# A change to a kernel

A Trainium2 kernel in raw Bass. Each change is traced through the code before it is run; then its result is given, and at the end why.

## The inputs

From the reference program:

~~~python
kernel_name = 'mk_adaln_ffn_d1_seqx_r4_ede8f9'
_drawn_inputs = setup_inputs
def setup_inputs(seed: int=0):
    np.random.seed(seed)
    _w = jnp.asarray
    def _rec_inputs():
        import jax
        import jax.numpy as jnp
        _rk = jax.random.key(seed)
        x = -0.000125 + 0.9999 * jax.random.normal(jax.random.fold_in(_rk, 1), (32, 256, 256), jnp.float32)
        _lenS = 256 - jax.random.randint(jax.random.fold_in(_rk, 7), (32,), 0, max(1, 256 // 4) + 1, jnp.int32)
        _lenS2 = 256 - jax.random.randint(jax.random.fold_in(_rk, 8), (32,), 0, max(1, 256 // 4) + 1, jnp.int32)
        cond_1024 = 0.00513981 + 1.0024 * jax.random.normal(jax.random.fold_in(_rk, 11), (32, 256), jnp.float32)
        return (x, cond_1024)
    x, cond_1024 = _rec_inputs()
    def _L0_cond_setup():
        import jax, jax.numpy as jnp
        import numpy as np
        IN_FEATURES = 256
        OUT_FEATURES = 256
        BATCH = 32
        SEQ = 256
        EPS = 1e-08
        key = jax.random.key(seed)
        k1, k2, k3 = jax.random.split(key, 3)
        Efou = jax.random.normal(k1, (BATCH, SEQ, IN_FEATURES), dtype=jnp.float32)
        y = jax.random.normal(k2, (BATCH, IN_FEATURES), dtype=jnp.float32)
        weight = jax.random.normal(k3, (IN_FEATURES, OUT_FEATURES), dtype=jnp.float32)
        return {'Efou': Efou, 'y': y, 'weight': weight}
    _L0_cond_all = _L0_cond_setup()
    _L0_cond_in = {k: v for k, v in _L0_cond_all.items() if k in ('weight',)}
    del _L0_cond_all
    def _L0_ffn_setup():
        import jax, jax.numpy as jnp
        import numpy as np
        B, S, D = (4, 512, 256)
        EXP = 4
        H = EXP * D
        E = 8
        TOP_K = 2
        key = jax.random.key(seed)
        ks = jax.random.split(key, 8)
        scale1 = 1.0 / np.sqrt(D)
        scale2 = 1.0 / np.sqrt(H)
        x = jax.random.normal(ks[0], (B, S, D), dtype=jnp.float32)
        W1 = jax.random.uniform(ks[1], (E, D, H), jnp.float32, -scale1, scale1)
        b1 = jax.random.uniform(ks[2], (E, H), jnp.float32, -scale1, scale1)
        W2 = jax.random.uniform(ks[3], (E, H, D), jnp.float32, -scale2, scale2)
        b2 = jax.random.uniform(ks[4], (E, D), jnp.float32, -scale2, scale2)
        Wr = jax.random.uniform(ks[5], (D, E), jnp.float32, -scale1, scale1)
        br = jax.random.uniform(ks[6], (E,), jnp.float32, -scale1, scale1)
        return {'input_emb': x, 'W1': W1, 'b1': b1, 'W2': W2, 'b2': b2, 'Wr': Wr, 'br': br}
    _L0_ffn_all = _L0_ffn_setup()
    _L0_ffn_in = {k: v for k, v in _L0_ffn_all.items() if k in ('W1', 'b1', 'W2', 'b2', 'Wr', 'br')}
    del _L0_ffn_all
    return {'x': x, 'cond_1024': cond_1024, 'L0_cond_weight': _L0_cond_in['weight'], 'L0_ffn_W1': _L0_ffn_in['W1'], 'L0_ffn_b1': _L0_ffn_in['b1'], 'L0_ffn_W2': _L0_ffn_in['W2'], 'L0_ffn_b2': _L0_ffn_in['b2'], 'L0_ffn_Wr': _L0_ffn_in['Wr'], 'L0_ffn_br': _L0_ffn_in['br']}
def setup_inputs(seed=0):
    import zlib
    import numpy as np
    out = dict(_drawn_inputs(seed))
    spreads = {}
    factors = {'L0_ffn_b1': 5.447, 'L0_ffn_b2': 4.419}
    for name, (base, spread) in spreads.items():
        noise = np.random.default_rng([zlib.crc32(name.encode()), seed]).standard_normal(out[name].shape)
        drawn = base * np.exp(spread * noise) if base else spread * noise
        out[name] = jnp.asarray(drawn.astype(out[name].dtype))
    for name, factor in factors.items():
        out[name] = (out[name] * factor).astype(out[name].dtype)
    return out
~~~

## The kernel

This version passes the check below. Parts that the changes do not touch are left out, as marked.

~~~python
import concourse.bass as bass
from concourse import mybir
from contextlib import ExitStack
def bass_adaln_moe_ffn(
    nc: bass.Bass,
    x: bass.AP,
    xT: bass.AP,
    condT: bass.AP,
    w: bass.AP,
    wT: bass.AP,
    wr: bass.AP,
    br: bass.AP,
# ... lines 13 to 17 left out
):
# ... lines 19 to 25 left out
    ds = bass.ds
    P = 128
    T, D = x.shape
    DC = D // P
    B = condT.shape[2]
    S = T // B
    ST = S // P
    NT = T // P
    E = br.shape[0]
    HC = b1.shape[2]
    NQ = experts.shape[1]
    CQ = HC // NQ
    QW = experts.shape[3]
    W1Q = DC * CQ * P
    TOPK = 2
    Q = (out.shape[0] - T) // P
    TB = Q * P
    UNITS = TOPK * T // P
    QB = 2
    TBT = QB * P
# ... lines 46 to 48 left out
    NSC = Q * NA + QB * (MAXB - NA)
# ... lines 50 to 55 left out
    LAG = 2
    LAG_WIDE = 3
    NHP = 3
    NHX = 4
    HP = 2
# ... lines 61 to 71 left out
    GT = U * ST
    NG = NT // GT
    HT = NT // 2
# ... lines 75 to 78 left out
    TG = P // JW
    NTG = NT // TG
    HG = NTG // 2
# ... lines 82 to 89 left out
    HPT = 3
# ... lines 91 to 102 left out
    with ctx:
        def sb(name, shape, dt, stack=ctx):
            return stack.enter_context(nc.sbuf_tensor(name, shape, dt))
        def sem(name):
            return ctx.enter_context(nc.semaphore(name))
# ... lines 108 to 117 left out
        b1_all = sb("b1_all", [P, E, HC], f32)
# ... lines 119 to 128 left out
        raw = [sb(f"raw{k}", [P, QW], f32) for k in range(NQ)]
# ... lines 130 to 132 left out
        w_parts = [sb(f"w_parts{k}", [P, 2, QW], f32r) for k in range(NQ // 2)]
# ... lines 134 to 158 left out
        before = sb("before", [P, P], bf16)
# ... lines 160 to 189 left out
        began = sb("began", [P, NQ], f32)
# ... lines 191 to 226 left out
        w_parts += [sb(f"w_parts{k}", [P, 2, QW], f32r, stage_b) for k in range(NQ // 2, NQ)]
        w_hi = [parts[:, 0, :] for parts in w_parts]
        w_lo = [parts[:, 1, :] for parts in w_parts]
        h = [sb(f"h{i}", [P, TB], f32, stage_b) for i in range(NHP)]
        h_hi = [sb(f"h_hi{i}", [P, TB], f32r, stage_b) for i in range(NHX)]
        h_lo = [sb(f"h_lo{i}", [P, TB], f32r, stage_b) for i in range(NHX)]
        z_hi = sb("z_hi", [P, DC, TB], f32r, stage_b)
        z_lo = sb("z_lo", [P, DC, TB], f32r, stage_b)
# ... lines 235 to 246 left out
        def x_slot(j):
            if j % NXS < U // XG:
                return x_buf[:, j % NXS]
            return raw[2 + j % NXS - U // XG][:].rearrange("p (c s) -> p c s", c=DC)
        psum = ctx.enter_context(nc.psum_tensor("psum", [P, 8, 512], f32))
        bank = [psum[:, i, :] for i in range(8)]
# ... lines 253 to 279 left out
        h_ps = [bank[i] for i in range(HPT)]
        y_ps = [bank[NHP + q] for q in range(Q)]
        zt_ps = [bank[NHP + Q + c] for c in range(DC)]
        zt_last = [bank[NHP - 1 + c][:, 0:P] for c in range(DC)]
# ... lines 284 to 329 left out
        s_negrow = sem("s_negrow")
        s_away = sem("s_away")
        s_rowhot = sem("s_rowhot")
        s_rowhot2 = sem("s_rowhot2")
        s_expert_bias = sem("s_expert_bias")
        s_part = sem("s_part")
        s_psb = sem("s_psb")
        s_tab = sem("s_tab")
        s_dec = sem("s_dec")
        s_early = sem("s_early")
        s_blocks = sem("s_blocks")
        s_idx_early = sem("s_idx_early")
        s_idx = sem("s_idx")
        s_raw = [sem(f"s_raw{k}") for k in range(NQ)]
        s_whi = sem("s_whi")
        s_wlo = sem("s_wlo")
        s_idxg = sem("s_idxg")
        s_idxp = sem("s_idxp")
        s_get = sem("s_get")
        s_first = [sem(f"s_first{q}") for q in range(Q)]
        s_hhi_act = sem("s_hhi_act")
        s_put = sem("s_put")
        s_zt = sem("s_zt")
        s_zhi = sem("s_zhi")
        s_zlo = sem("s_zlo")
        s_zt_part = sem("s_zt_part")
        s_zhi_part = sem("s_zhi_part")
        s_zlo_part = sem("s_zlo_part")
        s_rnext = sem("s_rnext")
        s_rcur = sem("s_rcur")
        s_b2r = sem("s_b2r")
        s_h1 = sem("s_h1")
        s_relu = sem("s_relu")
        s_hhi = sem("s_hhi")
        s_hlo = sem("s_hlo")
        s_h2 = sem("s_h2")
        s_rows_done = sem("s_rows_done")
# ... lines 367 to 372 stand in the diff
        N_BIAS = 2
        N_EARLY = 2
        N_BLOCKS = 5
        def back(c, n=NHP):
            return n if c >= n else c + 1 + (HC - 1 - c) % n
        def tiles_of(b, tail):
            return QB * b + MOVED if tail else Q * b
        def by_tile(a):
            return a.rearrange("p e n -> p n e")
        def last_of(eng):
            eng.wait_ge(s_blocks, N_BLOCKS)
            return eng.value_load(n_blocks[0:1, 1:2], min_val=NB_MIN - 1 - NA, max_val=MAXB - 1 - NA) + NA
        def row_hot_at(g):
            if g < HG:
                return early_row_hot[g][:]
            return row_hot[(LATE_DVE + LATE_ACT).index(g)][:]
        def is_early(b):
            return isinstance(b, int) and b < N1
        def row_of(b):
            return z_row[b % 2] if is_early(b) else z_row[0]
        def y_at(b):
            if isinstance(b, int) and b == NA - 1:
                return y_other
            return y[b % 2] if isinstance(b, int) and b < N1 - 1 else y[0]
        def rows_here(eng, b, tail=False):
            if tail:
                eng.wait_ge(s_get, b * (16 * QB) + 16 * (QB + MOVED - QB))
            elif isinstance(b, int) and b == 0:
                for q in range(Q):
                    eng.wait_ge(s_first[q], 16)
            else:
                eng.wait_ge(s_get, b * (16 * Q))
        def act_hi(b, c, tail=False):
            if tail:
                return c in TAIL_HI
            return isinstance(b, int) and b < N1 - 1 and c in ACT_HI
        def two_sums(b, tail):
# ... lines 410 to 414 left out
        def expert_of(eng, b):
# ... lines 416 to 420 left out
            return eng.value_load(block_expert[0:1, ds(b, 1)], min_val=0, max_val=E - 1)
        def segment_of(eng, b):
            if is_early(b):
                return eng.value_load(early_expert[0:1, b:b + 1], min_val=0, max_val=E - 1)
            return eng.value_load(block_segment[0:1, ds(b, 1)], min_val=0, max_val=NSEG - 1)
        block = ctx.enter_context(nc.Block())
        @block.sync
        def _(sp):
# ... lines 429 to 439 left out
            def store_z(g):
                sp.wait_ge(s_pick, (g + 1) * N_PICK)
                sp.dma_start(z_rows[ds(g * GT * P, GT * P), :].rearrange("(n p) z -> p n z", p=P),
                             z_of_group[g]).then_inc(s_zst[g], 16)
            def load_weights(e, k):
                sp.dma_start(raw[k][:], experts[e, k]).then_inc(s_raw[k], 16)
# ... lines 446 to 479 left out
            sp.dma_start(b1_all[:], b1).then_inc(s_expert_bias, 16)
# ... lines 481 to 491 left out
            for g in range(1, NSEG):
# ... lines 493 to 495 left out
                for k in range(NQ):
                    sp.wait_ge(s_raw[k], g * 16)
                    sp.wait_ge(s_wlo, b * NQ + k + 1)
# ... lines 499 to 501 left out
            for k in range(NQ):
                sp.wait_ge(s_raw[k], NSEG * 16)
        @block.gpsimd
        def _(pool):
# ... lines 506 to 535 left out
            def x_lo_of(b):
                pool.wait_ge(s_xhi, b + 1)
                pool.tensor_tensor(out=x_lo[b % NX][:], in0=x_s[b % NS][:], in1=x_hi[b % NX][:].bitcast(f32),
                                   op=ALU.subtract).then_inc(s_xlo, 1)
# ... lines 540 to 573 left out
            def gather(b, tail=False):
                tiles = QB if tail else Q
                pool.tensor_copy(idx_get[:, 0:tiles], idx_all[:, ds(tiles_of(b, tail), tiles)]).then_inc(s_idxg, 1)
# ... lines 577 to 596 left out
            def scatter_add(b, tail=False):
                tiles = QB if tail else Q
                pool.tensor_copy(idx_put[:, 0:tiles], idx_all[:, ds(tiles_of(b, tail), tiles)]).then_inc(s_idxp, 1)
# ... lines 600 to 648 left out
            pool.tensor_copy(idx_last[:, 0:QB], idx_all[:, ds(tiles_of(last, True), QB)]).then_inc(s_idx_last, 1)
# ... lines 650 to 656 left out
        def _(act):
# ... lines 658 to 695 left out
            def aways(n, r, g, half):
                if half == 0 and n >= 1:
                    act.wait_ge(s_rowhot2, n)
                for t in range(half * TG // 2, (half + 1) * TG // 2):
                    for k in range(TOPK):
                        act.activation(away[:, t, k, :], iota_row[:], ACT.Abs,
                                       bias=neg_row[:, k, (g - r * HG) * TG + t:(g - r * HG) * TG + t + 1]
                                       ).then_inc(s_away, 1)
            def row_hot_of(n):
                act.wait_ge(s_part, HG)
                act.wait_ge(s_away, (n + 1) * TG * TOPK)
                act.activation(row_hot_at(LATE_ACT[n]), away[:], ACT.Relu, bias=ones[:, 0:1],
# ... lines 708 to 715 left out
            def col_of_of(r, o, a):
                act.wait_ge(s_column, 2 * r + o + 1)
                tiles = slice(0, NT if r else HT)
                act.activation(col_of[:, tiles, a, :, o], by_tile(column[o][:, :, tiles]), ACT.Copy,
                               bias=float(o)).then_inc(s_colof, 1)
            def weights_hi(b, k, seg, fresh):
                act.wait_ge(s_raw[k], seg * 16 + 16)
                if not fresh:
                    act.wait_ge(s_h2, (b - 1) * HC + (k + 1) * CQ)
                act.activation(w_hi[k][:], raw[k][:], ACT.Copy).then_inc(s_whi, 1)
            def z_hi_of(b, fresh, width=TB):
                act.wait_ge(s_zt, b + 1)
                if not fresh:
                    act.wait_ge(s_h1, b * HC)
                for c in range(DC):
                    act.activation(z_hi[:, c, 0:width], zt_ps[c][:, 0:width], ACT.Copy).then_inc(s_zhi, 1)
            COPIES = ((0, 4), (0, 6), (1, 0), (1, 4))
            def copy_x(i):
                rows = T // INIT
                act.dma_start(out[ds(i * rows, rows), :], x[ds(i * rows, rows), :]).then_inc(s_init[i * 2 // INIT], 16)
            def second_half(b, c):
# ... lines 737 to 743 left out
                if (b, c) in ((3, 6), (5, 0)):
                    g = 2 if b == 3 else 3
                    act.wait_ge(s_latepick, N_PICK)
                    act.dma_start(z_rows[ds(g * GT * P, GT * P), :].rearrange("(n p) z -> p n z", p=P),
                                  z_of_group[g]).then_inc(s_zst[g], 16)
                if (b, c) == (5, 6):
                    act.wait_ge(s_negrow, 2)
                    aways(0, 1, LATE_ACT[0], 0)
                if (b, c) == (5, 7):
                    aways(0, 1, LATE_ACT[0], 1)
                if b in (6, 7) and c == 4:
                    hot_scaled(1, b - 6)
                if (b, c) == (6, 3):
                    row_hot_of(0)
                if (b, c) == (6, 6):
                    aways(1, 1, LATE_ACT[1], 0)
                if (b, c) == (6, 7):
                    aways(1, 1, LATE_ACT[1], 1)
                if (b, c) == (7, 3):
                    row_hot_of(1)
                if (b, c) == (7, 6):
                    aways(2, 1, LATE_ACT[2], 0)
                if (b, c) == (7, 7):
                    aways(2, 1, LATE_ACT[2], 1)
                if (b, c) == (8, 3):
                    row_hot_of(2)
                if b in (8, 9) and c == 4:
                    for g in range(BG):
                        partial_of(HG + (b - 8) * BG + g)
                if b == 9 and c in (6, 7):
                    col_of_of(1, 0, c - 6)
                if b == 10 and c in (3, 4):
                    col_of_of(1, 1, c - 3)
            def block_of_act(b, fresh, tail=False, final=False, known=None):
                wide = tail or is_early(b)
                width, n_h = (TBT, HPT) if tail else (TB, HP)
                if known is None:
                    e = expert_of(act, b)
                    seg = segment_of(act, b)
                    if not final:
# ... lines 784 to 790 stand in the diff
                    if act_hi(b, c, tail):
                        act.wait_ge(s_h2, b * HC + c + 1 - NHX)
                        act.activation(h_hi[c % NHX][:, 0:width], h_ps[c % n_h][:, 0:width], ACT.Relu,
                                       bias=b1_all[:, ds(e, 1), c]).then_inc(s_hhi_act, 1)
                    act.activation(h[c % NHP][:, 0:width], h_ps[c % n_h][:, 0:width], ACT.Relu,
                                   bias=b1_all[:, ds(e, 1), c]).then_inc(s_relu, 1)
                    if c == 0 and isinstance(b, int) and b < N1:
                        weights_hi(b, 2, seg, fresh)
                    if c == 1 and tail:
                        weights_hi(b, 3, seg, fresh)
                    if c == (2 if tail else 1):
                        act.wait_ge(s_rcur, b + 1)
                        for q in range(QB if tail else Q):
                            act.activation(b2_r[:, q, :], b2_all[:, ds(e, 1), :].rearrange("p a d -> p (a d)"),
                                           ACT.Copy, scale=r_cur[:, q:q + 1]).then_inc(s_b2r, 1)
                    if c == 2 and not tail:
                        weights_hi(b, 3, seg, fresh)
                    if c == (5 if wide else 4) and not final:
                        weights_hi(b + 1, 0, seg_next, False)
                    if c == 5 and not wide:
# ... lines 811 to 818 stand in the diff
                if not (isinstance(b, int) and b < N1 - 1):
                    weights_hi(b + 1, 2, seg_next, False)
            for b in range(HB, HB + NS - 1):
                act.wait_ge(s_zps, b - NS + 1)
                x_s_of(b)
            for b in range(HB, B - NZ):
                z_copy(b)
                if b in AT_SCALED:
                    hot_scaled(0, AT_SCALED.index(b))
                if b == AT_PARTS:
                    for g in range(BG):
                        partial_of(g)
                if b == AT_COLUMN:
                    break
                act.wait_ge(s_zps, b)
                x_s_of(b + NS - 1)
                if b == HB:
                    exps(1)
            for a in range(2):
                col_of_of(0, 0, a)
            for g in range(BG, HG):
                partial_of(g)
            x_s_of(B - 1)
            act.wait_ge(s_early, N_EARLY)
            seg_first = segment_of(act, 0)
            weights_hi(0, 0, seg_first, True)
            weights_hi(0, 1, seg_first, True)
            z_copy(B - 3)
            z_copy(B - 2)
            seg_second = segment_of(act, 1)
            act.wait_ge(s_bias, N_BIAS * 16)
            act.wait_ge(s_expert_bias, 2 * 16)
            act.wait_ge(s_zt_part, 1)
            for c in range(DC):
                act.activation(z_hi[:, c, 0:FIRST_ROWS], zt_ps[c][:, 0:FIRST_ROWS], ACT.Copy).then_inc(s_zhi_part, 1)
            act.wait_ge(s_zt, 1)
            for c in range(DC):
                act.activation(z_hi[:, c, FIRST_ROWS:TB], zt_last[c], ACT.Copy).then_inc(s_zhi, 1)
# ... lines 857 to 866 left out
        def _(dve):
# ... lines 868 to 877 left out
            def w_m_lo(u):
                for c in range(DC):
                    dve.tensor_tensor(out=w_m[u][:, 1, c, 0:D], in0=w_sb[:, c, :],
                                      in1=w_m[u][:, 0, c, 0:D].bitcast(f32), op=ALU.subtract).then_inc(s_w, 1)
# ... lines 882 to 905 left out
            for c in range(DC):
# ... lines 907 to 909 left out
                dve.tensor_tensor(out=m_all[:, 1, c, :], in0=m_ps[c][:, 0:HB * E],
                                  in1=m_all[:, 0, c, :].bitcast(f32), op=ALU.subtract).then_inc(s_w, 1)
# ... lines 912 to 928 left out
            def pick_step(n, g):
                if g < 2:
                    width, tiles, zs = GT, slice(g * GT, (g + 1) * GT), z_of_group[g]
                    tie, rest, prefer_g = tie_ps, rest_ps, prefer_ps
                    counted, base = s_pick, g * N_PICK
                else:
                    width, tiles, zs = HT, slice(HT, NT), z_all[:]
                    tie, rest = tie_late[:], rest_late[:]
                    counted, base = s_latepick, 0
                logit_g, expo_g = logit[:, 0:width], expo[:, 0:width]
# ... lines 939 to 941 left out
                prefer_all = prefer[:].unsqueeze(1).to_broadcast([P, width, E])
                def over_e(a):
                    return a[:, 0:width].unsqueeze(2).to_broadcast([P, width, E])
                if n == 1:
# ... lines 946 to 951 left out
                    bias = bias_ps if g < 2 else br_rep[:].unsqueeze(1).to_broadcast([P, width, E])
                    ins = dve.tensor_tensor(out=rest, in0=scores, in1=bias, op=ALU.add)
                else:
                    dve.wait_ge(counted, base + n - 1)
                if n == 2:
                    ins = dve.tensor_reduce(top[:, 0:width], rest, AX.X, ALU.max)
                if n == 3:
                    ins = dve.tensor_tensor(out=logit_g, in0=rest, in1=over_e(top), op=ALU.subtract)
# ... lines 960 to 963 left out
                if n == 5:
                    ins = dve.tensor_reduce(best[:, 0:width], tie, AX.X, ALU.max)
# ... lines 966 to 970 left out
                if n == 8:
                    ins = dve.tensor_reduce(top2[:, 0:width], rest, AX.X, ALU.max)
# ... lines 973 to 976 left out
                if n == 11:
                    ins = dve.tensor_reduce(best2[:, 0:width], rest, AX.X, ALU.max)
# ... lines 979 to 987 left out
                if n == 15:
                    ins = dve.tensor_reduce(total2[:, 0:width], rest, AX.X, ALU.add)
                if n == 16:
                    ins = dve.reciprocal(inv2[:, 0:width], total2[:, 0:width])
# ... lines 992 to 1002 left out
            def position(n, r):
# ... lines 1004 to 1013 left out
                if n == 2:
                    signal(dve.tensor_tensor(out=ahead[:] if r else ahead_ps, in0=incl[r][:], in1=total_ps,
                                             op=ALU.subtract), s_place)
# ... lines 1017 to 1032 left out
                if n == 9:
                    dve.scalar_tensor_tensor(out=neg_row[:], in0=over[:, 0], scalar=float(P), in1=place[:],
                                             op0=ALU.mult, op1=ALU.subtract).then_inc(s_negrow, 1)
# ... lines 1036 to 1055 left out
            def full_blocks(n):
# ... lines 1057 to 1068 left out
                if n == 5:
                    signal(dve.tensor_tensor(out=full_from[:], in0=ends[:, 0:E], in1=full_ps, op=ALU.subtract), s_block)
# ... lines 1071 to 1078 left out
            def early_experts():
                for k in range(NQ):
                    dve.memset(began[:, k:k + 1], 0.0).then_inc(s_wlo, 1)
# ... lines 1082 to 1155 left out
            def second_half(n):
# ... lines 1157 to 1193 left out
                if n == 36:
                    last(s_block)
                    dve.tensor_tensor(out=late_e[:], in0=nb_e[:], in1=full_e[:], op=ALU.subtract).then_inc(s_block, 1)
# ... lines 1197 to 1207 left out
                if n == 37:
                    last(s_block)
                    dve.tensor_tensor_scan(given_to[:], ones[:, 0:E], give[:], 0.0, ALU.mult, ALU.add).then_inc(s_block, 1)
                    signal(dve.tensor_tensor(out=late_e[:], in0=late_e[:], in1=give[:], op=ALU.subtract), s_block)
# ... lines 1212 to 1228 left out
                if n == 39:
                    last(s_block)
                    signal(dve.tensor_tensor(out=late_e[:], in0=ends[:, E:2 * E], in1=ends[:, E - 1:2 * E - 1],
                                             op=ALU.subtract), s_block)
# ... lines 1233 to 1236 left out
                    dve.tensor_tensor(out=jump[:], in0=ends[:, E - 1:2 * E - 1], in1=ends[:, 0:E],
                                      op=ALU.subtract).then_inc(s_block, 1)
# ... lines 1239 to 1245 left out
                if n == 40:
# ... lines 1247 to 1256 left out
                    signal(dve.scalar_tensor_tensor(out=begin[:], in0=ends[:, 2 * E - 1:NSEG - 1], scalar=float(QB), in1=whole_q[:],
                                                    op0=ALU.mult, op1=ALU.subtract), s_block)
# ... lines 1259 to 1262 left out
                    signal(dve.scalar_tensor_tensor(out=jump_tail[:], in0=jump_tail[:], scalar=float(MOVED), in1=jump[:],
                                                    op0=ALU.add, op1=ALU.subtract), s_block)
# ... lines 1265 to 1288 left out
                if n == 54:
                    last(s_block)
                    dve.tensor_scalar(block_segment[:], ended[:], float(NSEG - 1), None, ALU.min).then_inc(s_blocks, 1)
                    dve.wait_ge(s_blocks, 4)
                    dve.tensor_single_scalar(block_expert[:], block_segment[:], E - 1, op=ALU.bitwise_and).then_inc(s_blocks, 1)
                if n == 56:
                    dve.wait_ge(s_colps, 2)
                    step(dve.tensor_copy(col_j[:], col_ps[:]), s_colj)
                if 57 <= n <= 60:
                    some = slice((n - 57) * BG, (n - 56) * BG)
                    dve.tensor_tensor(out=col_hot[:, some, :],
                                      in0=iota_col[:].unsqueeze(1).to_broadcast([P, BG, NSC]),
                                      in1=col_j[:, some].unsqueeze(2).to_broadcast([P, BG, NSC]),
                                      op=ALU.is_equal).then_inc(s_colhot, 1)
                if n == 61:
                    dve.wait_ge(s_tab, 2)
                    signal(dve.scalar_tensor_tensor(out=free_id[:], in0=table_ps, scalar=0.0, in1=spare[:, 0:NSC],
                                                    op0=ALU.is_equal, op1=ALU.mult), s_block)
                if n == 62:
                    last(s_block)
                    dve.scalar_tensor_tensor(out=idx_all[:, 0:NSC], in0=free_id[:], scalar=-1.0, in1=table_ps,
                                             op0=ALU.add, op1=ALU.add).then_inc(s_idx, 1)
                    dve.tensor_scalar(idx_all[:, NSC:NSC + Q], spare[:, NSC:NSC + Q], -1.0, None, ALU.add).then_inc(s_idx, 1)
            TURN = ({2: (1, 2), 4: (3,), 5: (4, 5)},
                    {2: (6, 7, 8), 4: (9, 10), 5: (11, 12)},
                    {2: (13,), 4: (14, 15), 5: (16, 17)},
                    {2: (18, 19), 4: (20, 21), 5: (22, 23)},
                    {2: (24, 25, 26), 4: (27,), 5: (28,), 6: (29,)},
                    {2: (30,), 4: (34, 35), 5: (31,)},
                    {2: (32,), 4: (33,), 5: (36, 37)},
                    {2: (38,), 4: (39,), 5: (40,)},
                    {2: (41, 42), 4: (43,), 5: (44, 45)},
                    {2: (46, 47), 4: (48,), 5: (49, 50)},
                    {2: (51,), 4: (52,), 5: (53,), 6: (54,)},
                    {2: (56, 57), 4: (58,), 5: (59, 60)},
                    {2: (61, 62)})
            def weights_lo(b, k):
# ... lines 1326 to 1331 stand in the diff
                    dve.tensor_tensor(out=z_lo[:, c, 0:width], in0=zt_ps[c][:, 0:width], in1=z_hi[:, c, 0:width].bitcast(f32),
                                      op=ALU.subtract).then_inc(s_zlo, 1)
            def take_weights(b, fresh, tail=False, known=None):
                tiles = QB if tail else Q
                e = expert_of(dve, b) if known is None else known
                rows_here(dve, b, tail)
                if not fresh:
                    dve.wait_ge(s_rcur, b)
                dve.tensor_copy(r_next[:, 0:tiles],
                                row_of(b)[:, 0:tiles, ds(e + D, 1)].rearrange("p q a -> p (q a)")).then_inc(s_rnext, 1)
            def y_of(b, counted=s_y, tail=False):
                tiles = QB if tail else Q
                dve.wait_ge(s_b2r, tiles_of(b + 1, tail))
                if tail and isinstance(b, int) and b == NA:
                    dve.wait_ge(s_put, NA * (16 * Q))
                elif tail:
                    dve.wait_ge(s_put, b * (16 * QB) + 16 * (Q + MOVED))
                else:
                    dve.wait_ge(s_put, (b if isinstance(b, int) and b < N1 - 1 else b + 1) * (16 * Q))
                def low_sum(q):
                    dve.scalar_tensor_tensor(out=b2_r[:, q, :], in0=y_ps[q][:, D:2 * D], scalar=r_cur[:, q:q + 1],
                                             in1=b2_r[:, q, :], op0=ALU.mult, op1=ALU.add).then_inc(s_low_sum, 1)
                def whole_sum(q):
                    dve.scalar_tensor_tensor(out=y_at(b)[:, q, :], in0=y_ps[q][:, 0:D], scalar=r_cur[:, q:q + 1],
                                             in1=b2_r[:, q, :], op0=ALU.mult, op1=ALU.add).then_inc(counted, 1)
                two = two_sums(b, tail)
                for q in range(tiles):
                    if q < tiles - 1:
                        dve.wait_ge(s_rows_done, b * (tiles - 1) + q + 1 + (NA * (Q - QB) if tail else 0))
                    else:
                        dve.wait_ge(s_h2, (b + 1) * HC)
                    if not two:
                        whole_sum(q)
                        continue
                    low_sum(q)
                    if q >= 1:
                        dve.wait_ge(s_low_sum, (b - N1 + 1) * Q + q)
                        whole_sum(q - 1)
                if two:
                    dve.wait_ge(s_low_sum, (b - N1 + 2) * Q)
                    whole_sum(tiles - 1)
            def weights_of_block(b, fresh, tail=False):
                dve.wait_ge(s_rnext, b + 1)
                if not fresh:
                    dve.wait_ge(s_y, tiles_of(b, tail))
                dve.tensor_copy(r_cur[:], r_next[:]).then_inc(s_rcur, 1)
            def block_of_dve(b, fresh, tail=False, final=False):
                width = TBT if tail else TB
                wide = tail or is_early(b)
                after_tail = tail and not (isinstance(b, int) and b == NA)
                if after_tail:
                    given = sum(c in TAIL_HI for c in (HC - 2, HC - 1))
                else:
                    given = sum(act_hi(b - 1, c) for c in (HC - 2, HC - 1)) if isinstance(b, int) and b >= 1 else 0
                if not fresh:
                    y_of(b - 1, s_y, after_tail)
# ... lines 1388 to 1393 stand in the diff
                    if act_hi(b, c, tail):
                        dve.wait_ge(s_hhi_act, hhi_act(b, c, tail))
                        given += 1
                    else:
                        dve.tensor_copy(h_hi[i][:, 0:width], h[c % NHP][:, 0:width]).then_inc(s_hhi, 1 + given)
                        given = 0
# ... lines 1400 to 1408 stand in the diff
                    if c == (6 if wide else 4) and not final:
                        weights_lo(b + 1, 0)
                    if c == 5 and not wide:
                        weights_lo(b + 1, 1)
# ... lines 1413 to 1420 stand in the diff
            e_first = expert_of(dve, 0)
            dve.wait_ge(s_first[0], 16)
            weights_lo(0, 0)
            weights_lo(0, 1)
            for c in range(DC):
                dve.wait_ge(s_zhi_part, c + 1)
                dve.tensor_tensor(out=z_lo[:, c, 0:FIRST_ROWS], in0=zt_ps[c][:, 0:FIRST_ROWS],
                                  in1=z_hi[:, c, 0:FIRST_ROWS].bitcast(f32), op=ALU.subtract).then_inc(s_zlo_part, 1)
            for c in range(DC):
                dve.wait_ge(s_zhi, c + 1)
                dve.tensor_tensor(out=z_lo[:, c, FIRST_ROWS:TB], in0=zt_last[c],
                                  in1=z_hi[:, c, FIRST_ROWS:TB].bitcast(f32), op=ALU.subtract).then_inc(s_zlo, 1)
            take_weights(0, True, known=e_first)
            for b in range(N1):
                block_of_dve(b, b == 0)
            with dve.Fori(N1, NA) as b:
                block_of_dve(b, False)
            block_of_dve(NA, False, True)
            block_of_dve(NA + 1, False, True)
            last_block = last_of(dve)
            with dve.Fori(NA + 2, last_block) as b:
                block_of_dve(b, False, True)
            block_of_dve(last_block, False, True, True)
            y_of(last_block, s_y_last, True)
            dve.wait_ge(s_put, last_block * (16 * QB) + 16 * (Q + MOVED + QB))
            dve.tensor_copy(r_cur[:], r_next[:]).then_inc(s_rcur, 1)
        @block.tensor
        def _(pe):
            pe.wait_ge(s_ys, 3)
            for oc in range(DC):
                for c in range(DC):
                    ins = pe.matmul(d_ps[:, oc * B:(oc + 1) * B], w2_sb[:, c, oc * P:(oc + 1) * P], ys2[:, c, :],
                                    start=(c == 0), stop=(c == DC - 1))
            ins.then_inc(s_sum, 1)
            pe.wait_ge(s_const, N_CONST)
            pe.wait_ge(s_d, 5)
            for c in range(DC):
# ... lines 1458 to 1530 left out
            def table(r):
                groups, width = (NTG, NSC) if r else (HG, NSC1)
                pe.wait_ge(s_colhot, 1 + 4 * r)
                for g in range(groups):
                    pe.wait_ge(s_psb, g + 1)
                    ins = pe.matmul(table_ps[:, 0:width], partial[:, g * P:(g + 1) * P], (col_hot if r else col_hot_early)[:, g, :],
# ... lines 1537 to 1554 left out
            pe.wait_ge(s_whi, 1)
# ... lines 1556 to 1560 left out
                    pe.wait_ge(s_hot2, 2 * TOPK)
                    for g in range(HG, HG + BG):
                        parts(1, g)
                if (b, c) == (8, 6):
                    for g in range(HG + BG, NTG):
                        parts(1, g)
                if (b, c) == (10, 6):
                    pe.wait_ge(s_psb, NTG)
                    columns(1)
                if (b, c) == (11, 7):
                    table(1)
            def transpose_tile(b, q, c):
                return pe.transpose(zt_ps[c][:, q * P:(q + 1) * P].bitcast(f32r),
                                    row_of(b)[:, q, c * P:(c + 1) * P].bitcast(f32r), ident_r[:])
            def transpose_z(b, tail=False):
                rows_here(pe, b, tail)
                for c in range(DC):
                    for q in range(QB if tail else Q):
                        ins = transpose_tile(b, q, c)
                ins.then_inc(s_zt, 1)
            def w1(part, c, dc):
                o = dc * CQ * P + (c % CQ) * P
                return part[c // CQ][:, o:o + P]
            def w2(part, c):
                o = W1Q + (c % CQ) * D
                return part[c // CQ][:, o:o + D]
            def first_product(b, c, fresh, tail):
                width, n_h = (TBT, HPT) if tail else (TB, HP)
                if c % CQ == 0:
                    pe.wait_ge(s_wlo, (b + 1) * NQ + c // CQ + 1)
                if not (fresh and c < HP):
                    pe.wait_ge(s_relu, b * HC + c + 1 - (back(c, HPT) if tail else HP))
                hp = h_ps[c % n_h][:, 0:width]
                for dc in range(DC):
                    if c == 0:
                        pe.wait_ge(s_zlo, b * DC + dc + 1)
                    pe.matmul(hp, w1(w_hi, c, dc), z_hi[:, dc, 0:width], start=(dc == 0), stop=False)
# ... lines 1598 to 1603 stand in the diff
                yp = y_ps[q][:, 0:D]
                if two:
                    o = W1Q + (c % CQ) * D
                    both = y_ps[q][:, 0:2 * D].rearrange("p (k d) -> p k d", k=2)
                    if c == 0:
                        pe.matmul(both, hi, w_parts[c // CQ][:, :, o:o + D], start=True, stop=False)
                        return pe.matmul(yp, lo, w2(w_hi, c), start=False, stop=False)
                    pe.matmul(yp, lo, w2(w_hi, c), start=False, stop=False)
                    return pe.matmul(both, hi, w_parts[c // CQ][:, :, o:o + D], start=False, stop=(c == HC - 1))
                pe.matmul(yp, hi, w2(w_hi, c), start=(c == 0), stop=False)
                pe.matmul(yp, hi, w2(w_lo, c), start=False, stop=False)
                return pe.matmul(yp, lo, w2(w_hi, c), start=False, stop=(c == HC - 1))
            def second_product(b, c, fresh, tail):
                tiles = QB if tail else Q
                pe.wait_ge(s_hlo, b * HC + c + 1)
                if c == 0 and fresh:
                    pe.wait_ge(s_zcopy, B - HB)
                if c == 0 and not fresh:
                    pe.wait_ge(s_y, tiles_of(b, tail))
                for q in range(tiles):
                    ins = rows_of_product(c, q, two_sums(b, tail))
                    if c == HC - 1 and q < tiles - 1:
                        ins.then_inc(s_rows_done, 1)
                ins.then_inc(s_h2, 1)
# ... lines 1628 to 1634 stand in the diff
                        elif c == HC - 1:
                            ins.then_inc(s_rows_done, 1)
            def block_of_pe(b, fresh, tail=False, final=False, at_rows=4):
                lag = LAG_WIDE if tail or is_early(b) else LAG
# ... lines 1639 to 1646 stand in the diff
                if final:
                    last_products(b, lag)
                    return
                for c in range(HC - lag, HC):
                    second_product(b, c, fresh, tail)
            pe.wait_ge(s_first[0], 16)
            project_plain(B - 1, range(1))
            pe.wait_ge(s_zcopy, B - HB - 1)
            for q in range(Q - 1):
                pe.wait_ge(s_first[q], 16)
                for c in range(DC):
                    ins = transpose_tile(0, q, c)
            ins.then_inc(s_zt_part, 1)
            pe.wait_ge(s_first[Q - 1], 16)
            for c in range(DC):
                ins = pe.transpose(zt_last[c].bitcast(f32r), row_of(0)[:, Q - 1, c * P:(c + 1) * P].bitcast(f32r),
                                   ident_r[:])
            ins.then_inc(s_zt, 1)
            project_plain(B - 1, range(1, ST))
            for b in range(N1):
                block_of_pe(b, b == 0)
            with pe.Fori(N1, NA) as b:
                block_of_pe(b, False)
            last = last_of(pe)
            block_of_pe(NA, False, True)
            block_of_pe(NA + 1, False, True, at_rows=6)
            with pe.Fori(NA + 2, last) as b:
                block_of_pe(b, False, True)
            block_of_pe(last, False, True, True)
def kernel(**inputs):
    import numpy as _np
    import concourse.bacc as _bacc
    from concourse import mybir as _mybir
    from concourse.bass_utils import run_bass_kernel_spmd as _run
    P = 128
    Q = 3
    a = {k: _np.asarray(v) for k, v in inputs.items()}
    x = a["x"]
    B, S, D = x.shape
    w = a["L0_cond_weight"]
    W1, W2 = a["L0_ffn_W1"], a["L0_ffn_W2"]
    E, _, H = W1.shape
    HC, DC, NQ = H // P, D // P, 4
    q1 = W1.reshape(E, DC, P, NQ, H // NQ).transpose(0, 3, 2, 1, 4).reshape(E, NQ, P, -1)
    q2 = W2.reshape(E, NQ, HC // NQ, P, D).transpose(0, 1, 3, 2, 4).reshape(E, NQ, P, -1)
    arrays = {
# ... lines 1693 to 1700 left out
        "b1": a["L0_ffn_b1"].reshape(E, HC, P).transpose(2, 0, 1),
        "b2": a["L0_ffn_b2"],
    }
    NT = B * S // P
# ... lines 1705 to 1716 left out
~~~

## The check

Each version is built for the chip and then run in the instruction-level simulator with its race detector on. The run must end, and the outputs must be finite and agree with the reference within bounds. A version can fail by a data race, a semaphore race, a deadlock, NaN or inf, wrong values, a read of memory that it has not written, or a refusal by the build. The simulator fills memory that was never written with NaN and refuses most reads of bytes that still belong to an earlier tile.

## Change 1, to the kernel above

~~~diff
--- before.py
+++ after.py
@@ -367,6 +367,11 @@
         s_low_sum = sem("s_low_sum")
         s_idx_last = sem("s_idx_last")
         s_y_last = sem("s_y_last")
+        s_wlo_first = sem("s_wlo_first")
+        s_h1_tile = sem("s_h1_tile")
+        s_hhi_tile = sem("s_hhi_tile")
+        s_relu_tile = sem("s_relu_tile")
+        s_hlo_tile = sem("s_hlo_tile")
         s_y = sem("s_y")
         N_CONST = 20
         N_FOLD = 2
@@ -784,7 +789,23 @@
                         seg_next = segment_of(act, b + 1)
                 else:
                     e, seg, seg_next = known
+                def first_tile_of_last(c):
+                    act.wait_ge(s_h1_tile, 1)
+                    act.wait_ge(s_hlo, b * HC + c + 1 - back(c))
+                    act.wait_ge(s_h2, b * HC + c + 1 - NHX)
+                    act.activation(h_hi[c % NHX][:, 0:P], h_ps[c % n_h][:, 0:P], ACT.Relu,
+                                   bias=b1_all[:, ds(e, 1), c]).then_inc(s_hhi_tile, 1)
+                    act.activation(h[c % NHP][:, 0:P], h_ps[c % n_h][:, 0:P], ACT.Relu,
+                                   bias=b1_all[:, ds(e, 1), c]).then_inc(s_relu_tile, 1)
+                    act.wait_ge(s_h1_tile, 2)
+                    act.activation(h_hi[c % NHX][:, P:width], h_ps[c % n_h][:, P:width], ACT.Relu,
+                                   bias=b1_all[:, ds(e, 1), c]).then_inc(s_hhi_tile, 1)
+                    act.activation(h[c % NHP][:, P:width], h_ps[c % n_h][:, P:width], ACT.Relu,
+                                   bias=b1_all[:, ds(e, 1), c]).then_inc(s_relu_tile, 1)
                 for c in range(HC):
+                    if final and c == HC - 1:
+                        first_tile_of_last(c)
+                        return
                     act.wait_ge(s_h1, b * HC + c + 1)
                     if not (fresh and c < NHP):
                         act.wait_ge(s_hlo, b * HC + c + 1 - back(c))
@@ -811,8 +832,6 @@
                         weights_hi(b + 1, 1, seg_next, False)
                     if is_early(b):
                         second_half(b, c)
-                if final:
-                    return
                 z_hi_of(b + 1, False, width)
                 if wide:
                     weights_hi(b + 1, 1, seg_next, False)
@@ -1326,6 +1345,13 @@
                 dve.wait_ge(s_whi, b * NQ + k + 1)
                 dve.tensor_tensor(out=w_lo[k][:], in0=raw[k][:], in1=w_hi[k][:].bitcast(f32),
                                   op=ALU.subtract).then_inc(s_wlo, 1)
+            def w1_lo(b, k):
+                dve.wait_ge(s_whi, b * NQ + k + 1)
+                dve.tensor_tensor(out=w_lo[k][:, 0:W1Q], in0=raw[k][:, 0:W1Q], in1=w_hi[k][:, 0:W1Q].bitcast(f32),
+                                  op=ALU.subtract).then_inc(s_wlo_first, 1)
+            def w2_lo(k):
+                dve.tensor_tensor(out=w_lo[k][:, W1Q:], in0=raw[k][:, W1Q:], in1=w_hi[k][:, W1Q:].bitcast(f32),
+                                  op=ALU.subtract).then_inc(s_wlo, 1)
             def z_lo_of(b, width=TB):
                 for c in range(DC):
                     dve.wait_ge(s_zhi, b * DC + c + 1)
@@ -1388,6 +1414,17 @@
                 weights_of_block(b, fresh, tail)
                 for c in range(HC):
                     i = c % NHX
+                    if final and c == HC - 1:
+                        dve.wait_ge(s_relu_tile, 1)
+                        dve.wait_ge(s_hhi_tile, 1)
+                        dve.wait_ge(s_h2, b * HC + c + 1 - NHX)
+                        dve.tensor_tensor(out=h_lo[i][:, 0:P], in0=h[c % NHP][:, 0:P], in1=h_hi[i][:, 0:P].bitcast(f32),
+                                          op=ALU.subtract).then_inc(s_hlo_tile, 1)
+                        dve.wait_ge(s_relu_tile, 2)
+                        dve.wait_ge(s_hhi_tile, 2)
+                        dve.tensor_tensor(out=h_lo[i][:, P:width], in0=h[c % NHP][:, P:width],
+                                          in1=h_hi[i][:, P:width].bitcast(f32), op=ALU.subtract).then_inc(s_hlo_tile, 1)
+                        return
                     dve.wait_ge(s_relu, b * HC + c + 1)
                     if not (fresh and c < NHX):
                         dve.wait_ge(s_h2, b * HC + c + 1 - NHX)
@@ -1400,9 +1437,13 @@
                         dve.wait_ge(s_hhi, b * HC + c + 1)
                     dve.tensor_tensor(out=h_lo[i][:, 0:width], in0=h[c % NHP][:, 0:width], in1=h_hi[i][:, 0:width].bitcast(f32),
                                       op=ALU.subtract).then_inc(s_hlo, 1)
-                    if c == (0 if tail else 1):
+                    if final and c in (0, 2):
+                        w1_lo(b, 2 + c // 2)
+                    elif final and c in (1, 3):
+                        w2_lo(2 + c // 2)
+                    if c == (0 if tail else 1) and not final:
                         weights_lo(b, 2)
-                    if c == (2 if tail else 3):
+                    if c == (2 if tail else 3) and not final:
                         weights_lo(b, 3)
                     if c == (4 if fresh else 3) and not final:
                         take_weights(b + 1, False, tail)
@@ -1413,8 +1454,6 @@
                     if isinstance(b, int) and b < len(TURN):
                         for n in TURN[b].get(c, ()):
                             second_half(n)
-                if final:
-                    return
                 z_lo_of(b + 1, width)
                 if wide:
                     weights_lo(b + 1, 1)
@@ -1598,6 +1637,22 @@
                     pe.matmul(hp, w1(w_hi, c, dc), z_lo[:, dc, 0:width], start=False, stop=False)
                     ins = pe.matmul(hp, w1(w_lo, c, dc), z_hi[:, dc, 0:width], start=False, stop=(dc == DC - 1))
                 ins.then_inc(s_h1, 1)
+            def first_product_of_last(b, c):
+                if c // CQ >= 2 and c % CQ == 0:
+                    pe.wait_ge(s_wlo_first, c // CQ - 1)
+                elif c % CQ == 0:
+                    pe.wait_ge(s_wlo, (b + 1) * NQ + c // CQ + 1)
+                pe.wait_ge(s_relu, b * HC + c + 1 - back(c, HPT))
+                by_tiles = ((0, P), (P, TBT)) if c == HC - 1 else ((0, TBT),)
+                for lo, hi in by_tiles:
+                    hp = h_ps[c % HPT][:, lo:hi]
+                    for dc in range(DC):
+                        if c == 0:
+                            pe.wait_ge(s_zlo, b * DC + dc + 1)
+                        pe.matmul(hp, w1(w_hi, c, dc), z_hi[:, dc, lo:hi], start=(dc == 0), stop=False)
+                        pe.matmul(hp, w1(w_hi, c, dc), z_lo[:, dc, lo:hi], start=False, stop=False)
+                        ins = pe.matmul(hp, w1(w_lo, c, dc), z_hi[:, dc, lo:hi], start=False, stop=(dc == DC - 1))
+                    ins.then_inc(s_h1_tile if c == HC - 1 else s_h1, 1)
             def rows_of_product(c, q, two=False):
                 hi = h_hi[c % NHX][:, q * P:(q + 1) * P]
                 lo = h_lo[c % NHX][:, q * P:(q + 1) * P]
@@ -1628,7 +1683,12 @@
             def last_products(b, lag):
                 for q in range(QB):
                     for c in range(HC - lag, HC):
-                        pe.wait_ge(s_hlo, b * HC + c + 1)
+                        if c % CQ == 0:
+                            pe.wait_ge(s_wlo, (b + 1) * NQ + c // CQ + 1)
+                        if c == HC - 1:
+                            pe.wait_ge(s_hlo_tile, q + 1)
+                        else:
+                            pe.wait_ge(s_hlo, b * HC + c + 1)
                         ins = rows_of_product(c, q)
                         if q == QB - 1:
                             ins.then_inc(s_h2, 1)
@@ -1639,8 +1699,13 @@
                 for c in range(HC):
                     if c == (4 if fresh else at_rows if tail else 2) and not final:
                         transpose_z(b + 1, tail)
-                    first_product(b, c, fresh, tail)
+                    if final:
+                        first_product_of_last(b, c)
+                    else:
+                        first_product(b, c, fresh, tail)
                     if c >= lag:
+                        if final and c - lag == 4:
+                            pe.wait_ge(s_wlo, (b + 1) * NQ + 3)
                         second_product(b, c - lag, fresh, tail)
                     if is_early(b):
                         second_half(b, c)
~~~

### Trace

1. The hunks in order.
 - Semaphores: `s_wlo_first`, `s_h1_tile`, `s_hhi_tile`, `s_relu_tile`, `s_hlo_tile`.
 - ACT: `first_tile_of_last`, for c = HC-1 of the final block, reads `h_ps[c % n_h]` in two column halves and writes `h_hi` and `h`; the old `if final: return` goes.
 - DVE: `w1_lo` and `w2_lo` split `weights_lo` at column W1Q.
 - DVE, final c = HC-1: `h_lo` in two halves, then return. `weights_lo(b, 2)` and `(b, 3)` are replaced in the final block by the split forms at c = 0 to 3; the old return goes.
 - PE: `first_product_of_last`, with c = HC-1 in two column halves of one `h_ps` entry.
 - PE: `last_products` waits on `s_wlo` and `s_hlo_tile`; `block_of_pe` selects the new function and adds an `s_wlo` wait before the second product of chunk 4.

2. Constants. H = 1024 gives HC = 8; NQ = 4, CQ = 2, DC = 2, TBT = 256, P = 128. The final block has tail = True, lag = 3, n_h = HPT = 3, NHP = 3, NHX = 4. Chunk 7 uses `h_ps[1]`, `h[1]`, `h_hi[3]` and `h_lo[3]`.

3. Do the split weight counts still add up? The four `began` memsets give `s_wlo` a base of 4, so quarter k of block b is complete at (b+1)*4+k+1. In the final block DVE does `w1_lo(b, 2)` after c = 0 (`s_wlo_first` = 1), `w2_lo(2)` after c = 1 (`s_wlo` = (b+1)*4+3), `w1_lo(b, 3)` after c = 2 (`s_wlo_first` = 2) and `w2_lo(3)` after c = 3 (`s_wlo` = (b+1)*4+4). PE at c = 4 waits for `c // CQ - 1` = 1, and at c = 6 for 2. Both waits name the quarter whose W1 part is read next.

4. Is the W2 part ever read early? `second_product` of chunk 4 runs at c = 7, behind `pe.wait_ge(s_wlo, (b + 1) * NQ + 3)`. Chunk 5 uses the same quarter. Chunk 6 in `last_products` has `c % CQ == 0` and waits for (b+1)*4+4; chunk 7 follows it on PE. `w2_lo` has no `s_whi` wait, but `w1_lo` of the same k waited earlier on the same engine. Every W2 read is covered.

5. Could the new split overwrite `w_lo` while the previous block reads it? `weights_hi` with fresh False waits `s_h2` up to `(b - 1) * HC + (k + 1) * CQ`, and `w1_lo` waits for its `s_whi`. The previous block's readers have completed by then. The reload of `raw[k]` waits on `s_wlo`, which only the later `w2_lo` raises, and VectorE's queue is strict FIFO. The order of the copies therefore holds.

6. Do the chunk 7 waits meet? `back(7)` = 3, so ACT waits `s_hlo` for 8b+5, given by chunk 4, the former user of `h[1]`. `s_h2` for 8b+4 comes from `second_product` of chunk 3, which PE issues at c = 6, ahead of chunk 7. PE waits `s_relu` for 8b+5, given by chunk 4, the former reader of bank 1. ACT raises `s_relu_tile` and `s_hhi_tile` to 1 after `s_h1_tile` = 1, and to 2 after 2. DVE raises `s_hlo_tile` to 1 and then 2. PE reads q = 0 after 1 and q = 1 after 2. No cycle appears.

7. Is anything waiting for the counts that no longer rise? `s_h1`, `s_relu` and `s_hlo` stop one short in the final block. Their printed waiters ask at most for chunk 6 there, since nothing follows the final block. `y_of(last_block, ...)` needs `s_rows_done` (one increment at q = 0, chunk 7, through the `elif`) and `s_h2` at (b+1)*8, which three q = 1 increments complete after five earlier products. The returns inside the c loops skip only what the removed returns skipped, plus chunk 7 items that do not apply. The lines of `TAIL_HI` are left out, but chunk 7 no longer depends on it.

8. Does the second half's `start=True` damage the first half? Both halves lie in bank 1. The Trainium skill's PSUM page says a first matmul clears the written-bits of the whole bank on the quadrants it touches, not the data. The first half's group is already closed with `stop=(dc == DC - 1)`, and nothing accumulates onto it again, so the values stand.

9. Who touches bank 1 while PE writes its second half? `h_ps = [bank[i] for i in range(HPT)]`, so `h_ps[1][:, 0:128]` and `h_ps[1][:, 128:256]` are bytes 0 to 511 and 512 to 1023 of one 2 KiB bank, on all 128 partitions. PE issues six matmuls for columns 0:128, the last with `ins.then_inc(s_h1_tile ...)`, then goes straight into six more for columns 128:256. Between the trips of `for lo, hi in by_tiles` there is no wait at all; `s_relu` was waited once, before the loop, and `s_zlo` only for c = 0.

10. ACT, once past `act.wait_ge(s_h1_tile, 1)`, runs two activations that read `h_ps[c % n_h][:, 0:P]`. Its other waits are on `s_hlo` at 8b+5 and `s_h2` at 8b+4, both normally met by then; neither says that PE has finished the second half. The wait for `s_h1_tile` = 2 stands only behind these reads. So PE writes bank 1 while ScalarE reads bank 1, in all four quadrants.

11. Do disjoint columns excuse it? The Trainium skill's PSUM page says no: a TensorE write and a ScalarE read in the same bank and quadrant at once raise a collision even at different addresses, and guarding must be by bank and quadrant. The released activation begins as the six matmuls of the second half stream, so the overlap is the intended effect of the split and occurs on the ordinary schedule. The unchanged start-up path differs: its last tile goes to `zt_last`, in banks other than the `zt_ps` entries already being read.

12. Remaining places. DVE writes `h_lo[3][:, P:width]` while PE may read `h_lo[3][:, 0:P]`: SBUF bytes apart. ACT writes `h_hi[3][:, P:width]` apart from the bytes DVE and PE read. Both output tiles of `last_products` use separate `y_ps` banks. Five more semaphores are added; the full list is partly left out, so no total is formed.

13. Weighing: counts, values and slots hold. The fault is the unordered pair in step 10, PE's second-half matmuls against ACT's first-half activations in bank 1. Neither a hang nor wrong data is met before it. The forecast is a data race in the form of a PSUM bank conflict in the final block.

Verdict before the run: it fails with a data race (chance of passing: 7 in 100).

### Result

The version failed with a data race.

~~~text
PsumBankConflict: PSUM bank conflict (core 0): Activation READ(psum) and the earlier PE WRITE(psum) both use PSUM bank 1, partitions 0-31, and nothing orders them: the earlier instruction is PE instruction #5522 and engine Activation is only synchronized with PE instructions through #5516.
Prior Instruction I-9905 :  PE Matmult out=[dt.float32@psum_set+640:[[4096, 128], [1, 128]]] in=[dt.float32r@z_hi_set+512:[[768, 128], [1, 128]], dt.float32r@w_parts3_set+1408:[[2048, 128], [1, 128]]] start_tensor_calc=False stop_tensor_calc=True tile_size=(128, 128) tile_position=(0, 0)  update:S[s_h1_tile]++1
Current Instruction I-4299 : ACT Activation out=[dt.float32r@h_hi3_set:[[384, 128], [1, 128]]] in=[dt.float32@psum_set+512:[[4096, 128], [1, 128]], dt.float32@b1_all_set:R[Activation_tmp_4297][[64, 128], [8, 1]], 1, 0] func=ActivationFunctionType.Relu  update:S[s_hhi_tile]++1
~~~

## Why change 1 failed

Another version passed the same check. Against the failing version:

~~~diff
--- before.py
+++ after.py
@@ -798,9 +798,9 @@
                     act.activation(h[c % NHP][:, 0:P], h_ps[c % n_h][:, 0:P], ACT.Relu,
                                    bias=b1_all[:, ds(e, 1), c]).then_inc(s_relu_tile, 1)
                     act.wait_ge(s_h1_tile, 2)
-                    act.activation(h_hi[c % NHX][:, P:width], h_ps[c % n_h][:, P:width], ACT.Relu,
+                    act.activation(h_hi[c % NHX][:, P:width], zt_ps[0][:, 0:P], ACT.Relu,
                                    bias=b1_all[:, ds(e, 1), c]).then_inc(s_hhi_tile, 1)
-                    act.activation(h[c % NHP][:, P:width], h_ps[c % n_h][:, P:width], ACT.Relu,
+                    act.activation(h[c % NHP][:, P:width], zt_ps[0][:, 0:P], ACT.Relu,
                                    bias=b1_all[:, ds(e, 1), c]).then_inc(s_relu_tile, 1)
                 for c in range(HC):
                     if final and c == HC - 1:
@@ -1645,7 +1645,7 @@
                 pe.wait_ge(s_relu, b * HC + c + 1 - back(c, HPT))
                 by_tiles = ((0, P), (P, TBT)) if c == HC - 1 else ((0, TBT),)
                 for lo, hi in by_tiles:
-                    hp = h_ps[c % HPT][:, lo:hi]
+                    hp = zt_ps[0][:, 0:P] if lo else h_ps[c % HPT][:, 0:hi]
                     for dc in range(DC):
                         if c == 0:
                             pe.wait_ge(s_zlo, b * DC + dc + 1)
~~~

In the final block PE computes chunk 7 in two column halves of one PSUM bank: `hp = h_ps[c % HPT][:, lo:hi]` with `by_tiles = ((0, P), (P, TBT))`. Since 7 % 3 = 1, both halves lie in bank 1, at elements 512 to 639 and 640 to 767 of a partition.

PE runs six matmuls per half with no wait between the halves. The first half's last matmul raises `s_h1_tile` to 1. ACT passes `act.wait_ge(s_h1_tile, 1)` and reads `h_ps[c % n_h][:, 0:P]`. The message shows that read (psum_set+512) against the write at psum_set+640 by PE #5522. ACT is synchronized only through #5516, six matmuls earlier.

The deciding rule comes from the message and the PSUM page alike: two engines conflict by bank and quadrant, even on disjoint columns.

The repair moves the second half to `zt_ps[0]`, bank 3 + 3 = 6, for PE's writes and ACT's reads. Its earlier readers are done: PE waited for `s_zlo` at c = 0, DVE raises that after `s_zhi`, and no transpose follows in the final block. This is a cure. The PSUM page measures such overlaps on trn2 as collisions with wrong reads, so a chip would be harmed when the two accesses overlap. No chip run of this kernel is shown.

The trace in hindsight. Steps 9 to 11 decided it: one bank, six unguarded matmuls, and a ScalarE read released by the first half's signal; the message's gap from #5516 to #5522 is the same six. The passing version keeps the split of `w_lo`, the tile semaphores, the two-part `h_lo` and the lowered final counts, so the simulator accepts what steps 3 to 7 and 12 closed; it settles nothing about the chip. Steps 7 and 12 touched left-out lines (`TAIL_HI`, the full semaphore list) without resting the verdict on them. No second fault was named.

To carry over. When a matmul output is split by columns so that ScalarE may start on the first part, check that the parts lie in different PSUM banks, or that the reader waits for every TensorE write to that bank and quadrant, or that TensorE waits for the reader before it writes the next part there.
